# A change to a kernel

A Trainium2 kernel in Tile. Each change is traced through the code before it is run; then its result is given, and at the end why.

## The reference

~~~python
import numpy as np
import jax
import jax.numpy as jnp
def _softmax(x, axis=-1):
    return jax.nn.softmax(x, axis=axis)
def _gelu(x):
    return jax.nn.gelu(x, approximate=True)
def _silu(x):
    return jax.nn.silu(x)
def _sigmoid(x):
    return jax.nn.sigmoid(x)
def _layernorm(x, axis=-1, eps=1e-5):
    m = jnp.mean(x, axis=axis, keepdims=True)
    v = jnp.var(x, axis=axis, keepdims=True)
    return (x - m) / jnp.sqrt(v + eps)
def _scatter_add(tgt, idx, src, axis=0):
    return tgt.at[idx].add(src)
def _segment_sum(src, seg, n):
    return jax.ops.segment_sum(src, seg, n)
kernel_name = 'mk_adj_preln_d2_adj_512_f8782f'
def setup_inputs(seed: int = 0):
    np.random.seed(seed)
    _w = jnp.asarray
    def _rec_inputs():
        import jax
        import jax.numpy as jnp
        _gk = jax.random.key(seed)
        x = -0.0005207 + 1.001 * jax.random.normal(jax.random.fold_in(_gk, 1), (4096, 512), jnp.float32)
        _a = jax.random.bernoulli(jax.random.fold_in(_gk, 2), 0.000976562, (4096, 4096))
        _a = jnp.logical_or(_a, jnp.swapaxes(_a, -1, -2))
        _a = jnp.logical_or(_a, jnp.eye(4096, dtype=bool))
        adj = _a.astype(jnp.int32)
        return x, adj
    x, adj = _rec_inputs()
    def _L0_gnn_setup():
        import jax, jax.numpy as jnp
        import numpy as np
        N = 4096
        IN_FEAT = 512
        EMBED = 512
        HEADS = 8
        HEAD_DIM = EMBED // HEADS
        SCALING = HEAD_DIM ** (-0.5)
        key = jax.random.key(seed)
        ks = jax.random.split(key, 7)
        x = jax.random.normal(ks[0], (N, IN_FEAT), dtype=jnp.float32)
        adj = jax.random.randint(ks[1], (N, N), 0, 2, dtype=jnp.int32)
        s = 0.04
        WQ = jax.random.normal(ks[2], (EMBED, IN_FEAT), dtype=jnp.float32) * s
        WK = jax.random.normal(ks[3], (EMBED, IN_FEAT), dtype=jnp.float32) * s
        WV = jax.random.normal(ks[4], (EMBED, IN_FEAT), dtype=jnp.float32) * s
        we = jax.random.normal(ks[5], (1, HEAD_DIM), dtype=jnp.float32) * 0.1
        be = jnp.zeros((1,), dtype=jnp.float32)
        return {'x': x, 'adj': adj, 'WQ': WQ, 'WK': WK, 'WV': WV, 'we': we, 'be': be}
    _L0_gnn_all = _L0_gnn_setup()
    _L0_gnn_in = {k: v for k, v in _L0_gnn_all.items() if k in ('WQ', 'WK', 'WV', 'we', 'be', )}
    del _L0_gnn_all
    def _L1_gnn_setup():
        import jax, jax.numpy as jnp
        import numpy as np
        N, D_IN, D_OUT = (8192, 512, 512)
        key = jax.random.key(seed)
        ks = jax.random.split(key, 8)
        scale_in = 1.0 / np.sqrt(D_IN)
        scale_cat = 1.0 / np.sqrt(2 * D_OUT)
        return {'x': jax.random.normal(ks[0], (N, D_IN), dtype=jnp.float32), 'adj': jax.random.randint(ks[1], (N, N), 0, 2, dtype=jnp.int32), 'W_self': jax.random.uniform(ks[2], (D_IN, D_OUT), jnp.float32, -scale_in, scale_in), 'b_self': jax.random.uniform(ks[3], (D_OUT,), jnp.float32, -scale_in, scale_in), 'W_nb': jax.random.uniform(ks[4], (D_IN, D_OUT), jnp.float32, -scale_in, scale_in), 'b_nb': jax.random.uniform(ks[5], (D_OUT,), jnp.float32, -scale_in, scale_in), 'W_comb': jax.random.uniform(ks[6], (2 * D_OUT, D_OUT), jnp.float32, -scale_cat, scale_cat), 'b_comb': jax.random.uniform(ks[7], (D_OUT,), jnp.float32, -scale_cat, scale_cat)}
    _L1_gnn_all = _L1_gnn_setup()
    _L1_gnn_in = {k: v for k, v in _L1_gnn_all.items() if k in ('W_self', 'b_self', 'W_nb', 'b_nb', 'W_comb', 'b_comb', )}
    del _L1_gnn_all
    return {
        "x": x,
        "adj": adj,
        "L0_gnn_WQ": _L0_gnn_in["WQ"],
        "L0_gnn_WK": _L0_gnn_in["WK"],
        "L0_gnn_WV": _L0_gnn_in["WV"],
        "L0_gnn_we": _L0_gnn_in["we"],
        "L0_gnn_be": _L0_gnn_in["be"],
        "L1_gnn_W_self": _L1_gnn_in["W_self"],
        "L1_gnn_b_self": _L1_gnn_in["b_self"],
        "L1_gnn_W_nb": _L1_gnn_in["W_nb"],
        "L1_gnn_b_nb": _L1_gnn_in["b_nb"],
        "L1_gnn_W_comb": _L1_gnn_in["W_comb"],
        "L1_gnn_b_comb": _L1_gnn_in["b_comb"],
    }
def reference(x, adj, L0_gnn_WQ, L0_gnn_WK, L0_gnn_WV, L0_gnn_we, L0_gnn_be, L1_gnn_W_self, L1_gnn_b_self, L1_gnn_W_nb, L1_gnn_b_nb, L1_gnn_W_comb, L1_gnn_b_comb):
    import jax
    import jax.numpy as jnp
    def _L0_gnn_ref(x, adj, WQ, WK, WV, we, be):
        import jax, jax.numpy as jnp
        import numpy as np
        N = 4096
        IN_FEAT = 512
        EMBED = 512
        HEADS = 8
        HEAD_DIM = EMBED // HEADS
        SCALING = HEAD_DIM ** (-0.5)
        n = x.shape[0]
        Q = (x @ WQ.T).reshape(n, HEADS, HEAD_DIM).transpose(1, 0, 2)
        K = (x @ WK.T).reshape(n, HEADS, HEAD_DIM).transpose(1, 0, 2)
        V = (x @ WV.T).reshape(n, HEADS, HEAD_DIM).transpose(1, 0, 2)
        energy = Q @ we.T + be
        attn = jnp.einsum('hqd,hkd->hqk', Q, K) * SCALING + energy
        attn = attn + jnp.where(adj > 0, 0.0, -jnp.inf)
        attn = jax.nn.softmax(attn, axis=-1)
        hard = (attn == jnp.max(attn, axis=-1, keepdims=True)).astype(jnp.float32) / HEADS
        out = jnp.einsum('hqk,hkd->hqd', hard, V)
        return out.transpose(1, 0, 2).reshape(n, EMBED)
    def _L1_gnn_ref(x, adj, W_self, b_self, W_nb, b_nb, W_comb, b_comb):
        import jax, jax.numpy as jnp
        import numpy as np
        N, D_IN, D_OUT = (8192, 512, 512)
        mask = (adj > 0).astype(x.dtype)
        deg = jnp.sum(mask, axis=1, keepdims=True)
        agg = mask @ x / jnp.maximum(deg, 1.0)
        self_f = x @ W_self + b_self
        nb_f = agg @ W_nb + b_nb
        combined = jnp.concatenate([self_f, nb_f], axis=-1)
        out = combined @ W_comb + b_comb
        return jax.nn.relu(out)
    h = jnp.maximum(_layernorm(x, axis=-1), 0.0)
    x = x + _L0_gnn_ref(h, adj, L0_gnn_WQ, L0_gnn_WK, L0_gnn_WV, L0_gnn_we, L0_gnn_be)
    h = jnp.maximum(_layernorm(x, axis=-1), 0.0)
    x = x + _L1_gnn_ref(h, adj, L1_gnn_W_self, L1_gnn_b_self, L1_gnn_W_nb, L1_gnn_b_nb, L1_gnn_W_comb, L1_gnn_b_comb)
    return x
_drawn_inputs = setup_inputs
def setup_inputs(seed=0):
    import zlib
    import numpy as np
    out = dict(_drawn_inputs(seed))
    spreads = {}
    factors = {'L1_gnn_b_self': 8.0, 'L1_gnn_b_nb': 7.842, 'L1_gnn_b_comb': 4.748}
    for name, (base, spread) in spreads.items():
        noise = np.random.default_rng([zlib.crc32(name.encode()), seed]).standard_normal(out[name].shape)
        drawn = base * np.exp(spread * noise) if base else spread * noise
        out[name] = jnp.asarray(drawn.astype(out[name].dtype))
    for name, factor in factors.items():
        out[name] = (out[name] * factor).astype(out[name].dtype)
    return out
~~~

## The kernel

This version passes the check below. Parts that the changes do not touch are left out, as marked.

~~~python
from contextlib import ExitStack
import concourse.bass as bass
import concourse.tile as tile
from concourse import mybir
from concourse.bass import ds, ts
from concourse.masks import make_identity
from concourse._compat import with_exitstack
F32 = mybir.dt.float32
BF16 = mybir.dt.bfloat16
I32 = mybir.dt.int32
AF = mybir.ActivationFunctionType
ALU = mybir.AluOpType
AX = mybir.AxisListType
PSUM = bass.MemoryType.PSUM
DRAM = bass.MemoryType.DRAM
P = 128
D = 512
NC = D // P
H = 8
HD = D // H
# ... lines 21 to 23 left out
TIE = -(2.0**-25)
def layernorm(nc, pool, x, xn, n):
    st = pool.tile([P, n, 6], F32, tag="ln_st", name="ln_st")
# ... lines 27 to 69 left out
):
    nc = tc.nc
    N = x.shape[0]
    KT = N // P
    TB = 4
# ... lines 75 to 81 left out
    QCH = 1024
    dram = ctx.enter_context(tc.tile_pool(name="dram", bufs=1, space=DRAM))
# ... lines 84 to 94 left out
    with ExitStack() as l0:
# ... lines 96 to 99 left out
        with ExitStack() as pa:
# ... lines 101 to 103 left out
            psm = pa.enter_context(tc.tile_pool(name="psm", bufs=4, space=PSUM))
# ... lines 105 to 126 left out
            for b in range(NB):
# ... lines 128 to 140 left out
                for w_s, isq in ((wq_s, True), (wk_s, False)):
                    for e in range(NC):
                        pm = psm.tile([P, TB * P], F32, tag="pm", name="pm")
# ... lines 144 to 166 left out
                for t in range(TB):
                    pm = psm.tile([P, H, HD], F32, tag="pm", name="pv")
# ... lines 169 to 176 left out
                    for g in range(2):
                        dst = vS[:, b * TB + t] if g == 0 else vst[:, t]
# ... lines 179 to 196 left out
        with ExitStack() as pb:
            bp = pb.enter_context(tc.tile_pool(name="b", bufs=2))
            b3 = pb.enter_context(tc.tile_pool(name="b3", bufs=3))
# ... lines 200 to 202 left out
            def load_tile(g, qt):
# ... lines 204 to 208 left out
                for j in range(N // QCH):
                    at = b3.tile([P, QCH], I32, tag="adj", name="adj")
# ... lines 211 to 228 left out
            def compare(u, s, hf):
                S, m = u["S"][s], u["m"][s]
# ... lines 231 to 235 left out
            def scores(u, j):
                g, qt, pr = u["at"]
# ... lines 238 to 256 left out
            def rowmax(u, hf):
                for s in range(2):
                    S, m = u["S"][s], u["m"][s]
# ... lines 260 to 283 left out
            def values(u, k, hT):
                g, qt, pr = u["at"]
                s, gi = divmod(k, NG)
                if gi == 0:
                    u["av"] = ps_a.tile([P, 3 * HD], F32, tag="av", name="av")
                for i in range(G8):
                    kt = gi * G8 + i
                    nc.tensor.matmul(
                        u["av"],
                        hT[:, i, :],
                        vS[:, kt, 2 * pr + s].rearrange("p t d -> p (t d)"),
                        start=(kt == 0),
                        stop=(kt == KT - 1),
                    )
                if gi == NG - 1:
                    nc.vector.tensor_reduce(
                        u["o"][:, ts(2 * pr + s, HD)],
                        u["av"].rearrange("p (t d) -> p d t", t=3),
                        AX.X,
                        ALU.add,
                    )
                    if pr == 1 and s == 1:
                        xo = bp.tile([P, 2 * P], F32, tag="xo", name="xo")
                        nc.vector.scalar_tensor_tensor(
                            xo, u["o"], 1.0 / H, u["xg"], ALU.mult, ALU.add
                        )
                        nc.gpsimd.dma_start(x1_d[ts(qt, P), ts(g, 2 * P)], xo)
            tiles = [(g, qt) for g in range(2) for qt in range(KT)]
# ... lines 312 to 314 left out
            for ti in range(len(tiles) + 1):
                for pr in range(2):
                    u = None
                    if ti < len(tiles):
# ... lines 319 to 324 left out
                        u = {
                            "at": (g, qt, pr), "qT": qT, "xg": xg, "am": am, "o": o,
                            "S": [b3.tile([P, N], F32, tag="S", name="S") for _ in range(2)],
# ... lines 328 to 347 left out
                    if prev is not None:
                        values(prev, NK - 1, hT)
                        pg, pqt, ppr = prev["at"]
# ... lines 351 to 364 left out
    with ExitStack() as l1:
        rp = l1.enter_context(tc.tile_pool(name="l1res", bufs=1))
# ... lines 367 to 371 left out
        R = rp.tile([P, KT, D], F32, tag="R", name="R")
        with ExitStack() as pf:
            fp = pf.enter_context(tc.tile_pool(name="fold", bufs=1))
            pst = pf.enter_context(tc.tile_pool(name="pst1", bufs=2, space=PSUM))
            psm = pf.enter_context(tc.tile_pool(name="psm1", bufs=4, space=PSUM))
            wS = fp.tile([P, NC, D], F32, tag="wS", name="wS")
            wN = fp.tile([P, NC, D], F32, tag="wN", name="wN")
            bb = fp.tile([P, D], F32, tag="bb", name="bb")
            nc.sync.dma_start(bb, bcomb.rearrange("(o d) -> o d", o=1).to_broadcast([P, D]))
            with tc.tile_pool(name="foldtmp", bufs=1) as ft:
                for k, (wT, bias, dst) in enumerate(((wselfT, bself, wS), (wnbT, bnb, wN))):
                    wt = ft.tile([P, NC, D], F32, tag="wt", name="wt")
                    nc.sync.dma_start(wt, wT.rearrange("(c p) f -> p c f", p=P))
                    wc = ft.tile([P, NC, D], F32, tag="wc", name="wc")
# ... lines 386 to 391 left out
                    for i in range(NC):
                        pm = psm.tile([P, D], F32, tag="pm", name="pmw")
# ... lines 394 to 399 left out
                    pm = psm.tile([P, D], F32, tag="pm", name="pmb")
# ... lines 401 to 406 left out
            for qt in range(KT):
# ... lines 408 to 416 left out
                pg = psm.tile([P, D], F32, tag="pm", name="pg")
                pr_ = psm.tile([P, D], F32, tag="pm", name="pr")
# ... lines 419 to 425 left out
        with ExitStack() as pc:
            cp = pc.enter_context(tc.tile_pool(name="c", bufs=3))
            psc = pc.enter_context(tc.tile_pool(name="psc", bufs=2, space=PSUM))
            for qt in range(KT):
                mT = cp.tile([P, KT, P], BF16, tag="mT1", name="mT1")
                nc.sync.dma_start(mT, mT_d[qt])
                x1 = cp.tile([P, D], F32, tag="x1", name="x1")
# ... lines 433 to 441 left out
                nc.vector.scalar_tensor_tensor(
                    y, pa_, rdeg[:, qt : qt + 1], R[:, qt, :], ALU.mult, ALU.add
                )
                nc.vector.scalar_tensor_tensor(y, y, 0.0, x1, ALU.max, ALU.add)
# ... lines 446 to 448 left out
LIST = 24
LEV = 4
BINS = 32
META = 64
M_PEN = LIST
M_DEG = 2 * LIST
M_LN = M_DEG + 1
M_RD = M_LN + 2
# ... lines 457 to 465 stand in the diff
def stats_of(nc, pool, x, mv):
    st = pool.tile([P, 6], F32, tag="st_s", name="st_s")
    nc.vector.bn_stats(st, x)
    nc.vector.bn_aggr(mv, st)
def newton(nc, pool, v, r, n, steps):
    c = pool.tile([P, n], F32, tag="nw_c", name="nw_c")
    for _ in range(steps):
        nc.vector.tensor_tensor(c, r, r, ALU.mult)
        nc.vector.tensor_tensor(c, c, v, ALU.mult)
        nc.vector.tensor_scalar(c, c, -0.5, 1.5, ALU.mult, ALU.add)
        nc.vector.tensor_tensor(r, r, c, ALU.mult)
@with_exitstack
def sparse_path(
    ctx, tc, x, adj, wqT, wkT, wvT, we, be, wselfT, bself, wnbT, bnb, wcomb, bcomb, out
):
    nc = tc.nc
    N = x.shape[0]
    KT = N // P
# ... lines 484 to 494 stand in the diff
    identb = cp.tile([P, P], BF16, tag="sidb", name="sidb")
    beb = cp.tile([P, 1], F32, tag="sbe", name="sbe")
    hio = cp.tile([P, H], F32, tag="hio", name="hio")
    nc.gpsimd.iota(hio, [[1, H]], base=0, channel_multiplier=0, allow_small_or_imprecise_dtypes=True)
# ... lines 499 to 506 left out
    perm = cp.tile([P, KT], I32, tag="perm", name="perm")
    sidx = cp.tile([P, KT, LIST], I32, tag="sidx", name="sidx")
    smeta = cp.tile([P, KT, 8], F32, tag="smeta", name="smeta")
    cnts = cp.tile([P, KT], F32, tag="cnts", name="cnts")
    bb = cp.tile([P, D], F32, tag="sbb", name="sbb")
    wp = ctx.enter_context(tc.tile_pool(name="sw", bufs=1))
    EARLY_V = list(range(1, KT - 1, 2))
    late_v = [t for t in range(KT) if t not in EARLY_V]
    RING = 3
    room = wp.tile([P, KT * D], F32, tag="hT_R", name="hTall")
    def hT(t):
        k = RING + late_v0.index(t) if t in late_v0 else EARLY_V.index(t) % RING
        return room[:, ts(k, D)].rearrange("p (c q) -> p c q", q=P)
    late_v0 = list(late_v)
    spare = room[:, (RING + len(late_v)) * D :]
    ws = {}
    def load_w(name, w, tag):
# ... lines 524 to 530 stand in the diff
    with ExitStack() as pa:
        pa.enter_context(tc.manual_schedule())
        lp = pa.enter_context(tc.tile_pool(name="sl", bufs=1))
        li = pa.enter_context(ExitStack())
        ap = li.enter_context(tc.tile_pool(name="sa", bufs=2))
        l3 = pa.enter_context(ExitStack())
        a3 = l3.enter_context(tc.tile_pool(name="sa3", bufs=4))
        pst = pa.enter_context(tc.tile_pool(name="spst", bufs=2, space=PSUM))
        psm = pa.enter_context(tc.tile_pool(name="spsm", bufs=4, space=PSUM))
        psw = pa.enter_context(tc.tile_pool(name="spsw", bufs=2, space=PSUM))
        XB = 4
        st = [dict() for _ in range(KT)]
# ... lines 543 to 546 left out
        def load_adj(t):
            halves = []
            for j in range(2):
                k = (2 * t + j) % 7
                if k < 4:
                    at = a3.tile([P, N // 2], I32, tag="adjt", name="adjt")
                else:
                    at = spare[:, ts(k - 4, N // 2)].bitcast(I32)
# ... lines 555 to 557 left out
        def no_self(t):
            j, c = divmod(t * P, N // 2)
            blk = st[t]["adj"][j][:, c : c + P]
            st[t]["own"] = ap.tile([P, P], I32, tag="own", name="own", bufs=3)
# ... lines 562 to 593 left out
        zero = lp.tile([P, D], F32, tag="s0", name="s0")
        nc.gpsimd.memset(zero, 0.0)
        top = lp.tile([P, KT, LIST], F32, tag="top", name="top")
        degs = lp.tile([P, KT, 2], F32, tag="degs", name="degs")
        selfs = lp.tile([P, KT], F32, tag="selfs", name="selfs")
        slot0 = lp.tile([P, KT], F32, tag="slot0", name="slot0")
        tri = lp.tile([P, P], BF16, tag="tri", name="tri")
        onesb = lp.tile([P, P], BF16, tag="onesb", name="onesb")
        binv = lp.tile([P, BINS, KT], F32, tag="binv", name="binv")
# ... lines 603 to 610 stand in the diff
            nc.gpsimd.iota(
                slot0, [[P, KT]], base=-N, channel_multiplier=1,
                allow_small_or_imprecise_dtypes=True,
            )
# ... lines 615 to 653 left out
        def stats(t):
# ... lines 655 to 671 left out
        def norm(t):
            hn = ap.tile([P, D], F32, tag="hn", name="hn")
# ... lines 674 to 677 left out
            st[t]["hn"] = hn
        def turned(t):
            pt = pst.tile([P, NC, P], F32, tag="pt", name="pt")
            for c in range(NC):
                nc.tensor.transpose(pt[:, c, :], st[t]["hn"][:, ts(c, P)], ident)
            st[t]["pt"] = pt
        def turned_copy(t):
            nc.scalar.copy(hT(t), st[t]["pt"])
        def keys(t):
            st[t]["pk"] = psm.tile([P, D], F32, tag="pm", name="pk")
            project(st[t]["pk"], hT(t), ws["wk"])
        def keys_out(t):
            ks = ap.tile([P, D], F32, tag="ks", name="ks")
            nc.vector.scalar_tensor_tensor(
                ks.rearrange("p (h d) -> p h d", h=H),
# ... lines 693 to 699 stand in the diff
            return pv
# ... lines 701 to 707 stand in the diff
            nc.gpsimd.dma_start(W_d[ts(t, P), :], ww)
        def top24(dst, src, w1, w2):
            nc.vector.max(dst[:, 0:8], src)
            nc.vector.match_replace(w1, dst[:, 0:8], src, 0.0)
            nc.vector.max(dst[:, 8:16], w1)
            nc.vector.match_replace(w2, dst[:, 8:16], w1, 0.0)
            nc.vector.max(dst[:, 16:24], w2)
# ... lines 715 to 719 left out
        NBM = 8
        def decode(t0, n):
            W = n * LIST
            src = top[:, t0 : t0 + n, :].rearrange("p t l -> p (t l)")
            nc.vector.tensor_reduce(flag_col(), top[:, t0 : t0 + n, LIST - 1], AX.X, ALU.max)
# ... lines 725 to 734 left out
            pb = lp.tile([P, NBM * LIST], I32, tag="d_pb", name="d_pb")[:, :W]
# ... lines 736 to 759 left out
            mt = meta[:, t0 : t0 + n, :]
# ... lines 761 to 764 left out
            z = lp.tile([P, NBM, LIST], F32, tag="d_z", name="d_z")[:, :n]
            nc.vector.tensor_scalar(z, lf, 0.0, float(N + 1), ALU.is_le, ALU.mult)
            nc.vector.scalar_tensor_tensor(
                mt[:, :, 1:LIST], lf[:, :, 0 : LIST - 1], -1.0, z[:, :, 0 : LIST - 1],
                ALU.add, ALU.add,
            )
            rd = mt[:, :, M_RD]
            sf = selfs[:, t0 : t0 + n]
            nc.vector.tensor_tensor(rd, mt[:, :, M_DEG], sf, ALU.add)
            nc.vector.tensor_scalar(rd, rd, 1.0, None, ALU.max)
            nc.vector.reciprocal(rd, rd)
            nc.vector.tensor_tensor(mt[:, :, M_RD + 1], rd, sf, ALU.mult)
            yield
            yield
            nc.gpsimd.tensor_tensor(mt[:, :, 0], slot0[:, t0 : t0 + n], sf, ALU.mult)
            nc.gpsimd.tensor_scalar(mt[:, :, 0], mt[:, :, 0], float(N), None, ALU.add)
            pen = mt[:, :, M_PEN : M_PEN + LIST]
# ... lines 782 to 788 stand in the diff
                step(t, *args)
        for t in range(XB):
            stats(t)
        deviations(0)
        norm(0)
        turned(0)
        for t in range(XB, 2 * XB - 1):
            stats(t)
        decoding = None
        def decode_some(n):
            for _ in range(n):
                next(decoding, None)
        FROM_X = KT // 2
        for t in range(KT):
# ... lines 803 to 809 stand in the diff
            on(masks, t, 0)
            on(turned_copy, t)
            on(masks, t, 1)
            on(of_self, t)
            on(norm, t + 1)
            on(keys_out, t - 1)
            if t - 1 in EARLY_V:
                values_out(t - 1, st[t - 1]["pv"], ap, nc.gpsimd)
            on(words_out, t - 2)
            on(pack, t - 1)
            on(keys, t)
            if t in EARLY_V:
                st[t]["pv"] = values(t, psm)
            on(turned, t + 1)
# ... lines 824 to 827 left out
            on(words_top, t - 2)
            on(stats, t + 2 * XB - 1)
            if t % XB == 0 and t + XB < KT:
                deviations(t + XB)
            if t - 1 in BATCHES[1:]:
                if decoding:
                    decode_some(99)
                k = BATCHES.index(t - 1)
                decoding = decode(BATCHES[k - 1], BATCHES[k] - BATCHES[k - 1])
            if decoding:
                decode_some(2 if t < 28 else 4)
        load_w("wq", wqT, "w_a")
# ... lines 840 to 847 stand in the diff
        l3.close()
        fo = pa.enter_context(tc.tile_pool(name="sfo", bufs=3))
        def more_values(n):
            for t in late_v[:n]:
                values_out(t, values(t, psm), fo, nc.scalar)
            del late_v[:n]
# ... lines 854 to 858 left out
        rank = rk.tile([P, KT], I32, tag="rank", name="rank")
        nc.vector.tensor_scalar(rank, degc, float(BINS - 1), None, ALU.min)
        nc.vector.tensor_copy(degc, rank)
        oh = rk.tile([P, BINS, KT], BF16, tag="r_oh", name="r_oh")
        nc.vector.tensor_tensor(
            oh, degc.unsqueeze(1).to_broadcast([P, BINS, KT]), binv, ALU.is_equal
# ... lines 865 to 869 left out
        pts = [psm.tile([P, HF], F32, tag="pm", name="r_pt") for k in range(2)]
# ... lines 871 to 873 left out
        pps = [psm.tile([P, HF], F32, tag="pm", name="r_pp") for k in range(2)]
# ... lines 875 to 916 left out
        pp = psm.tile([P, 2, KT], F32, tag="pm", name="r_pm")
# ... lines 918 to 928 left out
        nc.vector.scalar_tensor_tensor(perm, pp[:, 1, :], float(P), p0, ALU.mult, ALU.add)
    with ExitStack() as pb:
        gp = pb.enter_context(tc.tile_pool(name="sg", bufs=4))
        bp = pb.enter_context(tc.tile_pool(name="sb", bufs=2))
# ... lines 933 to 945 stand in the diff
            new = nc.gpsimd.indirect_dma_start(
                out=dst, out_offset=bass.IndirectOffsetOnAxis(ap=perm[:, r : r + 1], axis=0),
                in_=src, in_offset=None,
            )
            for old in puts:
                tc.declare_no_dep(new.ins, old.ins, reason="disjoint rows")
            puts.append(new)
            last[0] = new
        puts, last = [], [None]
        gap = cp.tile([P, 1], F32, tag="gap", name="gap")
        def transposed(src):
            pt = pst.tile([P, NC, P], F32, tag="tr", name="tr")
            for c in range(NC):
                nc.tensor.transpose(pt[:, c, :], src[:, ts(c, P)], ident)
# ... lines 960 to 967 stand in the diff
        def query_norm(r):
            s = st[r]
            nc.scalar.copy(smeta[:, r, :], s["km"][:, D + M_DEG : D + M_DEG + 8])
            s["hq"] = bp.tile([P, D], F32, tag="hn", name="hq")
# ... lines 972 to 975 left out
        def query_turn(r):
            st[r]["hqp"] = transposed(st[r]["hq"])
        def query_copy(r):
            s = st[r]
            s["hqT"] = bp.tile([P, NC, P], F32, tag="hqT", name="hqT")
            nc.scalar.copy(s["hqT"], s["hqp"])
        def query(r):
            s = st[r]
            s["q"] = psq.tile([P, D], F32, tag="q", name="q")
            project(s["q"], s["hqT"], ws["wq"])
        def key_gathers(r):
            S = CAPS[r]
            tiles = [(st[r]["km"][:, 0:D].unsqueeze(1), 0, 1)]
# ... lines 989 to 1007 stand in the diff
                    pr[:, :g, :], s["q"].unsqueeze(1).to_broadcast([P, g, D]), kk, ALU.mult
                )
                nc.vector.tensor_reduce(
                    sc[:, g0 : g0 + g, :],
                    pr[:, :g, :].rearrange("p g (h d) -> p g h d", h=H), AX.X, ALU.add,
                )
            s["sc"] = sc
        def winners(r):
            s = st[r]
            S = CAPS[r]
            sc = s["sc"]
            idf = s["km"][:, D : D + LIST]
            pen = s["km"][:, D + M_PEN : D + M_PEN + LIST]
            nc.vector.tensor_tensor(
                sc[:, :S, :], sc[:, :S, :], pen[:, :S].unsqueeze(2).to_broadcast([P, S, H]),
                ALU.add,
            )
            m = bp.tile([P, H], F32, tag="m", name="m")
            nc.vector.tensor_reduce(
                m, sc[:, :S, :].rearrange("p s h -> p h s"), AX.X, ALU.max
            )
            nc.vector.tensor_tensor(
# ... lines 1030 to 1035 stand in the diff
                sc[:, :S, :], sc[:, :S, :], idf[:, :S].unsqueeze(2).to_broadcast([P, S, H]),
                ALU.mult,
            )
            win = bp.tile([P, H], F32, tag="win", name="win")
# ... lines 1040 to 1046 stand in the diff
        def layer1_stats(r):
# ... lines 1048 to 1054 stand in the diff
            nc.vector.tensor_scalar(v, mv[:, 1:2], EPS, None, ALU.add)
            rs = bp.tile([P, 1], F32, tag="rs1", name="rs1")
            nc.scalar.activation(rs, v, AF.Sqrt)
            s.update(xo=xo, mv=mv, v=v, rs=rs)
        def layer1_norm(r):
            s = st[r]
            xo, mv, v, rs = (s[k] for k in ("xo", "mv", "v", "rs"))
            nc.vector.reciprocal(rs, rs)
# ... lines 1063 to 1069 stand in the diff
            st[r]["hnp"] = transposed(st[r]["hn"])
        def layer1_copy(r):
            s = st[r]
            s["hT1"] = bp.tile([P, NC, P], F32, tag="hT1", name="hT1")
            nc.scalar.copy(s["hT1"], s["hnp"])
        def layer1(r):
            s = st[r]
            for k, w in (("pg", wN), ("pr", wS)):
                s[k] = psm.tile([P, D], F32, tag="pm", name=k)
                project(s[k], s["hT1"], w)
        def layer1_move(r):
            s = st[r]
            s["gs"] = bp.tile([P, D], F32, tag="gs", name="gs")
# ... lines 1083 to 1100 stand in the diff
                )
                nc.sync.dma_start(
                    F[:, ds((2 * k + 1) * NC, NC), :],
                    wcomb[ts(k, D), :].rearrange("(c p) f -> p c f", p=P),
                )
                for c in range(NC):
# ... lines 1107 to 1134 stand in the diff
            for r in range(DENSE):
                gather(wg[:, r, :], W_d[:, :], perm[:, r : r + 1])
            return wg
        def dense_turn(wg):
            wT = wp.tile([P, 2, DENSE, P], I32, tag="w_a", name="wT")
            for a in range(0, DENSE, 2):
                pt = pst.tile([P, NC, P], F32, tag="tr", name="tr")
                for h in range(2):
                    for b in range(2):
                        nc.tensor.transpose(pt[:, 2 * h + b, :], wg[:, a + b, ts(h, P)], ident)
                nc.vector.tensor_copy(
# ... lines 1146 to 1220 stand in the diff
    r = 0
    while r < KT:
        e = r
        while e < KT and CAPS[e] == CAPS[r]:
            e += 1
        nc.vector.tensor_scalar(
            over[:, r:e], smeta[:, r:e, 0], float(CAPS[r] - 1), 256.0, ALU.is_gt, ALU.mult
        )
        r = e
    nc.vector.tensor_scalar(cnts, cnts, float(H), 256.0, ALU.not_equal, ALU.mult)
    nc.vector.tensor_tensor(over, over, cnts, ALU.max)
    nc.vector.tensor_tensor(over, over, flags, ALU.max)
    with tc.tile_pool(name="spsf", bufs=1, space=PSUM) as psf:
        fm = fp.tile([P, 1], F32, tag="fm", name="fm")
        nc.vector.tensor_reduce(fm, over, AX.X, ALU.max)
        nc.vector.tensor_scalar(fm, fm, 256.0, None, ALU.is_ge)
# ... lines 1237 to 1241 left out
    with ExitStack() as pd:
        dp = pd.enter_context(tc.tile_pool(name="sd", bufs=4))
        gp = pd.enter_context(tc.tile_pool(name="sdg", bufs=3))
# ... lines 1245 to 1249 left out
        def dense_mask(s):
            mk = gp.tile([P, 2, DENSE, P], F32, tag="mk", name="mk")
            nc.vector.tensor_scalar(
                mk.rearrange("p h b q -> p (h b q)").bitcast(I32),
                wT.rearrange("p h b q -> p (h b q)"), 22 - s, 0x40000000,
# ... lines 1255 to 1257 left out
        def dense_keys(s):
            gk = gp.tile([P, 2, D], F32, tag="gk", name="gk")
            nc.scalar.dma_start(
                gk, G_d[ds(s * SEG, SEG), :].rearrange("(h p) f -> p h f", p=P)
            )
            keys[s] = gk
        def dense_sum(s):
            todo = [(h, r) for h in range(2) for r in range(DENSE)]
            if s == NPL - 1:
                todo.sort(key=lambda hr: hr[1])
            for h, r in todo:
                nc.tensor.matmul(
# ... lines 1270 to 1281 stand in the diff
        def put():
            put_rows(out[:, :], *done.pop(0))
        def total(g, n):
            acc = dp.tile([P, D], F32, tag="acc", name="acc", bufs=2)
            nc.vector.tensor_reduce(
                acc, g[:, 0:n, :].rearrange("p n f -> p f n"), AX.X, ALU.add
            )
            return acc
        def halved(g, n):
            while n > 1:
# ... lines 1292 to 1335 left out
def kernel_body(tc, *args):
    left = sparse_path(tc, *args)
# ... lines 1338 to 1343 left out
        nc.dram_tensor(n, a.shape, mybir.dt.from_np(a.dtype), kind="ExternalInput").ap()
# ... lines 1345 to 1369 left out
~~~

## The check

Each version is built for the chip and then run in the instruction-level simulator with its race detector on. The run must end, and the outputs must be finite and agree with the reference within bounds. A version can fail by a data race, a semaphore race, a deadlock, NaN or inf, wrong values, a read of memory that it has not written, or a refusal by the build. The simulator fills memory that was never written with NaN and refuses most reads of bytes that still belong to an earlier tile. Tile gives a tile its slot at its first write; tiles of one tag take their slots in the order in which the code first writes them, while other ready work may be reordered; a deadlock over slots is found when the kernel is built.

## Change 1, to the kernel above

~~~diff
--- before.py
+++ after.py
@@ -457,9 +457,13 @@
 ROW = D + META
 M_X = ROW
 ROWX = ROW + D
+VKX = D + ROWX
 CAPS = (24, 15, 14, 13, 12, 12, 12, 11, 11, 11, 10, 10, 10, 10, 9, 9,
         9, 9, 9, 8, 8, 8, 8, 8, 7, 7, 7, 7, 6, 6, 6, 5)
 GRP = 4
+VTILE = 16
+LISTV = CAPS[VTILE]
+FIRST = 7
 GMAX = 10
 DENSE = 8
 MAGIC = 0x5F3759DF
@@ -484,11 +488,10 @@
     TB = 2
     NB = KT // TB
     dram = ctx.enter_context(tc.tile_pool(name="sdram", bufs=1, space=DRAM))
-    K_d = dram.tile([N + P, ROWX], F32, tag="K_d", name="K_d")
-    V_d = dram.tile([N * H, HD], F32, tag="V_d", name="V_d")
+    K_d = dram.tile([N + P, VKX], F32, tag="K_d", name="K_d")
     G_d = dram.tile([N + P, D], F32, tag="G_d", name="G_d")
     W_d = dram.tile([N, SEG], F32, tag="W_d", name="W_d")
-    X1_d = dram.tile([N, D], F32, tag="X1_d", name="X1_d")
+    X1_d = dram.tile([N, 2, D], F32, tag="X1_d", name="X1_d")
     cp = ctx.enter_context(tc.tile_pool(name="sconst", bufs=1))
     ident = cp.tile([P, P], F32, tag="sid", name="sid")
     make_identity(nc, ident)
@@ -524,7 +527,6 @@
         t = wp.tile([P, NC, D], F32, tag=tag, name=name)
         nc.sync.dma_start(t, w.rearrange("(c p) f -> p c f", p=P))
         ws[name] = t
-    V_w = V_d.rearrange("(n h) d -> n (h d)", h=H)
     def project(dst, h, w):
         for c in range(NC):
             nc.tensor.matmul(dst, h[:, c, :], w[:, c, :], start=(c == 0), stop=(c == NC - 1))
@@ -603,8 +605,8 @@
         pio = lp.tile([P, P], F32, tag="pio", name="pio")
         pcol = lp.tile([P, 1], F32, tag="pcol", name="pcol")
         def pads():
-            for c in range(0, ROWX, D):
-                w = min(D, ROWX - c)
+            for c in range(0, VKX, D):
+                w = min(D, VKX - c)
                 nc.gpsimd.dma_start(K_d[N : N + P, c : c + w], zero[:, 0:w])
             nc.gpsimd.dma_start(G_d[N : N + P, :], zero)
         def tables():
@@ -693,7 +695,7 @@
                 st[t]["pk"].rearrange("p (h d) -> p h d", h=H), HD**-0.5,
                 web.unsqueeze(1).to_broadcast([P, H, HD]), ALU.mult, ALU.add,
             )
-            nc.gpsimd.dma_start(K_d[ts(t, P), 0:D], ks)
+            nc.gpsimd.dma_start(K_d[ts(t, P), D : 2 * D], ks)
         def values(t, ps):
             pv = ps.tile([P, D], F32, tag="pm", name="pv")
             project(pv, hT(t), ws["wv"])
@@ -701,7 +703,7 @@
         def values_out(t, pv, pool, eng):
             vs = pool.tile([P, D], F32, tag="gs", name="vs")
             nc.scalar.activation(vs, pv, AF.Copy, scale=1.0 / H)
-            eng.dma_start(V_w[ts(t, P), :], vs)
+            return eng.dma_start(K_d[ts(t, P), 0:D], vs)
         def words_out(t):
             ww = ap.tile([P, SEG], F32, tag="ww", name="ww")
             nc.scalar.copy(ww, st[t]["pw"])
@@ -782,7 +784,7 @@
             nc.gpsimd.tensor_scalar(pen, mt[:, :, 0:LIST], float(N), NEG, ALU.is_ge, ALU.mult)
             nc.gpsimd.tensor_scalar(pen, pen, beb, None, ALU.add)
             nc.gpsimd.dma_start(
-                K_d[ds(t0 * P, n * P), D:ROW].rearrange("(t p) f -> p t f", p=P), mt
+                K_d[ds(t0 * P, n * P), 2 * D : D + ROW].rearrange("(t p) f -> p t f", p=P), mt
             )
         def on(step, t, *args):
             if 0 <= t < KT:
@@ -803,7 +805,7 @@
             on(load_x, t + 2 * XB)
             on(load_adj, t + 2)
             if t < FROM_X:
-                nc.sync.dma_start(K_d[ts(t, P), M_X:ROWX], st[t]["x"])
+                nc.sync.dma_start(K_d[ts(t, P), D + M_X : VKX], st[t]["x"])
             if t == 3:
                 nc.scalar.dma_start(beb, be.rearrange("(o d) -> o d", o=1).to_broadcast([P, 1]))
             on(no_self, t + 1)
@@ -840,8 +842,10 @@
         for b in range(4):
             n = (KT - FROM_X) * P // 4
             nc.sync.dma_start(
-                K_d[ds(FROM_X * P + b * n, n), M_X:ROWX], x[ds(FROM_X * P + b * n, n), :]
-            )
+                K_d[ds(FROM_X * P + b * n, n), D + M_X : VKX], x[ds(FROM_X * P + b * n, n), :]
+            )
+        for t in late_v[6:]:
+            nc.sync.dma_start(K_d[ts(t, P), 0:D], zero)
         nc.sync.dma_start(bb, bcomb.rearrange("(o d) -> o d", o=1).to_broadcast([P, D]))
         for b, bias in zip(bcs, (bself, bnb)):
             nc.sync.dma_start(b, bias.rearrange("(c p) -> p c", p=P))
@@ -933,13 +937,18 @@
         xp = pb.enter_context(tc.tile_pool(name="sbx", bufs=8))
         psq = pb.enter_context(tc.tile_pool(name="spsq", bufs=2, space=PSUM))
         pst = pb.enter_context(tc.tile_pool(name="spst2", bufs=2, space=PSUM))
-        psm = pb.enter_context(tc.tile_pool(name="spsm2", bufs=4, space=PSUM))
+        psm = pb.enter_context(tc.tile_pool(name="spsm2", bufs=3, space=PSUM))
+        psk = pb.enter_context(tc.tile_pool(name="spsk", bufs=1, space=PSUM))
         pb.enter_context(tc.manual_schedule())
-        def gather(dst, src, idx):
+        def gather(dst, src, idx, at=0):
             last[0] = nc.gpsimd.indirect_dma_start(
                 out=dst, out_offset=None, in_=src,
-                in_offset=bass.IndirectOffsetOnAxis(ap=idx, axis=0),
-            )
+                in_offset=bass.IndirectOffsetOnAxis(ap=idx, axis=0), element_offset=at,
+            )
+            if at:
+                for w in written:
+                    tc.declare_no_dep(last[0].ins, w.ins, reason="other columns")
+        written = []
         def put_rows(dst, r, src):
             if puts and puts[-1] is last[0]:
                 nc.gpsimd.memset(gap, 0.0)
@@ -960,8 +969,15 @@
             return pt
         st = [dict() for _ in range(KT)]
         def rows(r):
-            km = xp.tile([P, ROWX], F32, tag="km", name="km", bufs=8)
-            gather(km, K_d[:, :], perm[:, r : r + 1])
+            if r in wide:
+                k = OWNS - 1 - fused.index(r) % OWNS
+                own = big[:, OWN0 + k * VKX : OWN0 + (k + 1) * VKX]
+                gather(own, K_d[:, :], perm[:, r : r + 1])
+                km = own[:, D:VKX]
+                st[r]["own"] = own
+            else:
+                km = xp.tile([P, ROWX], F32, tag="km", name="km", bufs=8)
+                gather(km, K_d[:, :], perm[:, r : r + 1], D)
             st[r].update(km=km, xg=km[:, M_X:ROWX])
         def lists(r):
             nc.vector.tensor_copy(sidx[:, r, :], st[r]["km"][:, D : D + LIST])
@@ -989,19 +1005,35 @@
             todo = []
             for g0 in range(1, S, GRP):
                 g = min(GRP, S - g0)
+                if r in fused:
+                    kv = big[:, ds((g0 - 1) * 2 * D, g * 2 * D)].rearrange(
+                        "p (g d) -> p g d", d=2 * D
+                    )
+                    for i in range(g):
+                        todo.append((kv[:, i, :], K_d[:, :], sidx[:, r, g0 + i : g0 + i + 1]))
+                    tiles.append((kv[:, :, D:], g0, g))
+                    continue
                 kg = gp.tile([P, GRP, D], F32, tag="kg", name="kg")
                 for i in range(g):
-                    todo.append((kg[:, i, :], K_d[:, :], sidx[:, r, g0 + i : g0 + i + 1]))
+                    todo.append((kg[:, i, :], K_d[:, :], sidx[:, r, g0 + i : g0 + i + 1], D))
                 tiles.append((kg[:, :g, :], g0, g))
             st[r]["kg"] = tiles
             return todo
         def value_gathers(r):
             s = st[r]
-            s["o"] = xp.tile([P, D], F32, tag="o", name="o", bufs=2)
-            return [(s["o"][:, ts(h, HD)], V_d[:, :], s["vi"][:, h : h + 1]) for h in range(H)]
+            s["o"] = xp.tile([P, D], F32, tag="o", name="o", bufs=3)
+            return [(s["o"][:, ts(h, HD)], V_h, s["vi"][:, h : h + 1]) for h in range(H)]
+        V_h = K_d.rearrange("n (a d) -> (n a) d", d=HD)
+        def own_values(r):
+            s = st[r]
+            s["o"] = xp.tile([P, D], F32, tag="o", name="o", bufs=3)
+            if r in wide:
+                nc.scalar.copy(s["o"], s["own"][:, 0:D])
+            else:
+                gather(s["o"], K_d[:, :], perm[:, r : r + 1])
         def scores(r):
             s = st[r]
-            sc = bp.tile([P, LIST, H], F32, tag="sc", name="sc")
+            sc = bp.tile([P, LIST, H], F32, tag="sc", name="sc", bufs=1)
             for kk, g0, g in s["kg"]:
                 pr = bp.tile([P, GRP, D], F32, tag="pr", name="pr", bufs=1)
                 nc.vector.tensor_tensor(
@@ -1030,6 +1062,18 @@
                 sc[:, :S, :], sc[:, :S, :], m.unsqueeze(1).to_broadcast([P, S, H]), ALU.subtract
             )
             scf = sc[:, :S, :].rearrange("p s h -> p (s h)")
+            if r in fused:
+                best = psk.tile([P, LISTV, H], F32, tag="best", name="best")[:, :S, :]
+                bf = best.rearrange("p s h -> p (s h)")
+                nc.vector.tensor_scalar(bf, scf, TIE, None, ALU.is_ge)
+                for k in range(1, S):
+                    nc.vector.copy_predicated(
+                        s["o"].rearrange("p (h d) -> p h d", h=H),
+                        best[:, k, :].bitcast(I32).unsqueeze(2).to_broadcast([P, H, HD]),
+                        big[:, ds((k - 1) * 2 * D, D)].rearrange("p (h d) -> p h d", h=H),
+                    )
+                nc.vector.tensor_reduce(cnts[:, r : r + 1], bf, AX.X, ALU.add)
+                return
             nc.vector.tensor_scalar(scf, scf, TIE, None, ALU.is_ge)
             nc.vector.tensor_reduce(cnts[:, r : r + 1], scf, AX.X, ALU.add)
             nc.vector.tensor_tensor(
@@ -1040,7 +1084,7 @@
             nc.vector.tensor_reduce(
                 win, sc[:, :S, :].rearrange("p s h -> p h s"), AX.X, ALU.add
             )
-            nc.vector.tensor_scalar(win, win, float(N - 1), float(H), ALU.min, ALU.mult)
+            nc.vector.tensor_scalar(win, win, float(N - 1), float(VKX // HD), ALU.min, ALU.mult)
             vi = xp.tile([P, H], I32, tag="vi", name="vi")
             nc.vector.tensor_tensor(vi, win, hio, ALU.add)
             s["vi"] = vi
@@ -1048,7 +1092,7 @@
             s = st[r]
             xo = xp.tile([P, D], F32, tag="xo", name="xo", bufs=2)
             nc.vector.tensor_tensor(xo, s["xg"], s["o"], ALU.add)
-            nc.sync.dma_start(X1_d[ts(r, P), :], xo)
+            nc.sync.dma_start(X1_d[ts(r, P), 0, :], xo)
             mv = bp.tile([P, 2], F32, tag="mv1", name="mv1")
             stats_of(nc, bp, xo, mv)
             v = bp.tile([P, 1], F32, tag="v1", name="v1")
@@ -1063,7 +1107,7 @@
             newton(nc, bp, v, rs, 1, 1)
             nb = bp.tile([P, 1], F32, tag="nb1", name="nb1")
             nc.vector.scalar_tensor_tensor(nb, mv[:, 0:1], -1.0, rs, ALU.mult, ALU.mult)
-            hn = bp.tile([P, D], F32, tag="hn1", name="hn1")
+            hn = bp.tile([P, D], F32, tag="hn1", name="hn1", bufs=3)
             nc.scalar.activation(hn, xo, AF.Relu, bias=nb, scale=rs)
             s["hn"] = hn
         def layer1_turn(r):
@@ -1083,18 +1127,17 @@
             nc.scalar.copy(s["gs"], s["pg"])
         def layer1_out(r):
             s = st[r]
-            own = bp.tile([P, D], F32, tag="own", name="own", bufs=1)
+            own = bp.tile([P, D], F32, tag="own", name="own")
             nc.vector.scalar_tensor_tensor(
                 own, s["pg"], smeta[:, r, M_RD + 1 - M_DEG : M_RD + 2 - M_DEG], bb,
                 ALU.mult, ALU.add,
             )
-            nc.vector.tensor_tensor(R[:, r, :], s["pr"], own, ALU.add)
+            nc.vector.tensor_tensor(own, s["pr"], own, ALU.add)
+            nc.sync.dma_start(X1_d[ts(r, P), 1, :], own)
         def scatter(r):
             put_rows(G_d[:, :], r, st[r]["gs"])
             st[r] = None
-        F = None
         def load_fold():
-            F = wp.tile([P, 4 * NC + 2, D], F32, tag="hT_R", name="sF")
             for k, wT in enumerate((wselfT, wnbT)):
                 nc.sync.dma_start(
                     F[:, ds(2 * k * NC, NC), :], wT.rearrange("(c p) f -> p c f", p=P)
@@ -1107,28 +1150,25 @@
                     nc.vector.tensor_copy(
                         F[:, 4 * NC + k, ts(c, P)], bcs[k][:, c : c + 1].to_broadcast([P, P])
                     )
-            return F
-        folded = [None, None]
-        def fold(k):
-            folded[k] = []
-            wc = F[:, ds((2 * k + 1) * NC, NC), :]
-            for i in range(NC):
+        folded = []
+        def fold(*parts):
+            for k, i, pm in folded:
+                if i < NC:
+                    nc.scalar.copy((wS, wN)[k][:, i, :], pm)
+                else:
+                    nc.vector.tensor_tensor(bb, pm, bb, ALU.add)
+            folded.clear()
+            for k, i in parts:
                 pm = psm.tile([P, D], F32, tag="pm", name="pmw")
-                project(pm, F[:, ds(2 * k * NC, NC), ts(i, P)], wc)
-                folded[k].append(pm)
-        def fold_copy(k):
-            for i, pm in enumerate(folded[k]):
-                nc.scalar.copy((wS, wN)[k][:, i, :], pm)
-            folded[k] = psm.tile([P, D], F32, tag="pm", name="pmb")
-            project(
-                folded[k], F[:, 4 * NC + k, :].rearrange("p (c q) -> p c q", q=P),
-                F[:, ds((2 * k + 1) * NC, NC), :],
-            )
-        def fold_bias(k):
-            nc.vector.tensor_tensor(bb, folded[k], bb, ALU.add)
+                if i < NC:
+                    left = F[:, ds(2 * k * NC, NC), ts(i, P)]
+                else:
+                    left = F[:, 4 * NC + k, :].rearrange("p (c q) -> p c q", q=P)
+                project(pm, left, F[:, ds((2 * k + 1) * NC, NC), :])
+                folded.append((k, i, pm))
         between = {
-            2: [(fold, 0)], 3: [(fold_copy, 0)], 4: [(fold_bias, 0), (fold, 1)],
-            5: [(fold_copy, 1)], 6: [(fold_bias, 1)],
+            2: [(0, 0), (0, 1), (0, 2)], 3: [(0, 3), (1, 0), (1, 1)],
+            4: [(1, 2), (1, 3), (0, NC)], 5: [(1, NC)], 6: [],
         }
         def dense_words():
             wg = bp.tile([P, DENSE, SEG], F32, tag="pr", name="wg", bufs=1)
@@ -1146,75 +1186,124 @@
                     wT[:, :, a : a + 2, :], pt.rearrange("p (h b) q -> p h b q", h=2)
                 )
             return wT
-        def on(step, r):
-            if 0 <= r < KT:
-                return step(r)
+        fused, apart = list(range(VTILE, KT)), list(range(VTILE))
+        turns = apart[:FIRST]
+        left, last_tiles, m = apart[FIRST:], fused[-3:], KT - FIRST - 3
+        n = m - len(left)
+        for k in range(m):
+            f = (k + 1) * n // m
+            turns.append(fused[f - 1] if f > k * n // m else left.pop(0))
+        turns += last_tiles
+        pos = {r: p for p, r in enumerate(turns)}
+        OWN0 = (LISTV - 1) * 2 * D
+        OWNS = (KT * D - OWN0) // VKX
+        wide = [r for r in fused if r not in last_tiles]
+        plan = {k: {} for k in ("value", "stats", "turn", "layer1", "move")}
+        ready, tail = [], []
+        for r in turns:
+            p = pos[r]
+            if r in fused:
+                ready.append((p + 1, p, r))
+            else:
+                v = p + 3 if p + 2 > FIRST and turns[p + 2] in apart else p + 2
+                plan["value"][r] = v
+                ready.append((v + 1, p, r))
+        i = 0
+        while ready:
+            ripe = sorted(e for e in ready if e[0] <= i)
+            for e in ripe[: 2 if i >= KT - 4 else 1]:
+                ready.remove(e)
+                r = e[2]
+                plan["stats"][r] = i
+                plan["turn"][r] = t = i if i >= KT - 1 else i + 1
+                if t + 1 < KT:
+                    plan["layer1"][r] = t + 1
+                    plan["move"][r] = t + 2
+                else:
+                    tail.append(r)
+            i += 1
+        def on(step, i):
+            if 0 <= i < KT:
+                return step(turns[i])
             return []
-        LAST = {
-            "value": {KT - 1: KT},
-            "stats": {KT - 1: KT + 1},
-            "turn": {KT - 3: KT, KT - 2: KT + 1, KT - 1: KT + 1},
-            "copy": {KT - 3: KT + 1, KT - 2: KT + 2, KT - 1: KT + 3},
-            "layer1": {
-                KT - 5: KT, KT - 4: KT + 1, KT - 3: KT + 2, KT - 2: KT + 2, KT - 1: KT + 3
-            },
-            "move": {
-                KT - 5: KT + 1, KT - 4: KT + 2, KT - 3: KT + 3, KT - 2: KT + 3, KT - 1: KT + 4
-            },
-        }
-        def late(step, kind, i, lag):
+        def late(step, kind, i):
             out_ = []
-            for r in range(KT):
-                if LAST[kind].get(r, r + lag) == i:
+            for r in turns:
+                if plan[kind].get(r) == i:
                     out_ += step(r) or []
             return out_
-        for i in range(-5, KT + 5):
+        big = None
+        for i in range(-5, KT + 1):
             if i == 1:
-                F = load_fold()
+                big = wp.tile([P, KT * D], F32, tag="hT_R", name="big")
+                F = big[:, 0 : (4 * NC + 2) * D].rearrange("p (c f) -> p c f", f=D)
+                load_fold()
             if i == 3:
                 wS = wp.tile([P, NC, D], F32, tag="w_b", name="swS")
                 wN = bp.tile([P, NC, D], F32, tag="swN", name="swN", bufs=1)
-            if i == 7:
-                R = wp.tile([P, KT, D], F32, tag="hT_R", name="sR")
             if i == KT:
-                late(layer1_stats, "stats", i, 3)
-            a, b = on(key_gathers, i), late(value_gathers, "value", i, 2)
+                late(layer1_stats, "stats", i)
+                late(layer1_norm, "stats", i)
+            a, b = on(key_gathers, i), late(value_gathers, "value", i)
             while a or b:
                 for q, n in ((a, max(1, round(len(a) / max(1, len(b))))), (b, 1)):
                     for g in q[:n]:
                         gather(*g)
                     del q[:n]
             on(rows, i + 5)
+            late(layer1_move, "move", i)
             on(query_copy, i + 2)
-            late(layer1_copy, "copy", i, 5)
-            late(layer1_move, "move", i, 7)
-            if i >= KT:
-                late(layer1_out, "move", i, 7)
-            if i != KT:
-                late(layer1_stats, "stats", i, 3)
+            late(layer1_copy, "layer1", i)
+            if 0 <= i < KT and turns[i] in fused:
+                own_values(turns[i])
+            if i == KT:
+                late(layer1_out, "move", i)
+            else:
+                late(layer1_stats, "stats", i)
             on(query_norm, i + 4)
             on(query, i + 1)
-            late(layer1, "layer1", i, 6)
-            if i == KT + 3:
-                wT = dense_turn(wg)
+            if i in between:
+                fold(*between[i])
+            late(layer1, "layer1", i)
             if i in (-1, 0):
                 n = 5 if i < 0 else KT
                 for t in late_v[:n]:
-                    values_out(t, values(t, psm), bp, nc.sync)
+                    written.append(values_out(t, values(t, psm), bp, nc.sync))
                 del late_v[:n]
-            for step, k in between.get(i, ()):
-                step(k)
             on(scores, i)
             if i < KT:
-                late(layer1_out, "move", i, 7)
-            late(scatter, "move", i, 7)
-            if i == KT + 1:
+                late(layer1_out, "move", i)
+            late(scatter, "move", i)
+            if i < KT:
+                on(winners, i)
+                late(layer1_norm, "stats", i)
+            on(query_turn, i + 3)
+            if i < KT:
+                late(layer1_turn, "turn", i)
+            on(lists, i + 4)
+        hTs = gp.tile([P, GRP, NC, P], F32, tag="kg", name="hTs")
+        gss = gp.tile([P, GRP, D], F32, tag="kg", name="gss")
+        for k, r in enumerate(tail):
+            s = st[r]
+            if plan["turn"][r] == KT:
+                layer1_turn(r)
+            s["hT1"] = hTs[:, k]
+            nc.scalar.copy(s["hT1"], s["hnp"])
+            s["pg"] = psm.tile([P, D], F32, tag="pm", name="pg")
+            project(s["pg"], s["hT1"], wN)
+            if k == 1:
                 wg = dense_words()
-            on(winners, i)
-            late(layer1_norm, "stats", i, 3)
-            on(query_turn, i + 3)
-            late(layer1_turn, "turn", i, 4)
-            on(lists, i + 4)
+            s["gs"] = gss[:, k]
+            nc.scalar.copy(s["gs"], s["pg"])
+            put_rows(G_d[:, :], r, s["gs"])
+        for k, r in enumerate(tail):
+            s = st[r]
+            s["pr"] = psm.tile([P, D], F32, tag="pm", name="pr")
+            project(s["pr"], s["hT1"], wS)
+            if k == 0:
+                wT = dense_turn(wg)
+            s["pg"] = s["gs"]
+            layer1_out(r)
     fl = ExitStack()
     fp = fl.enter_context(tc.tile_pool(name="sfl", bufs=1))
     over = fp.tile([P, KT], F32, tag="over", name="over")
@@ -1270,12 +1359,17 @@
                     dacc[r], masks[s][:, h, r, :], keys[s][:, h, :],
                     start=(s == 0 and h == 0), stop=(s == NPL - 1 and h == 1),
                 )
+        x1r = wp.tile([P, KT * D], F32, tag="hT_R", name="x1r")
+        XS = KT // 2
         def load_x1(r):
-            x1 = dp.tile([P, D], F32, tag="x1", name="x1", bufs=9)
-            nc.sync.dma_start(x1, X1_d[ts(r, P), :])
+            k = x1n[0] % XS
+            x1n[0] += 1
+            x1 = x1r[:, ts(k, 2 * D)].rearrange("p (a f) -> p a f", a=2)
+            nc.sync.dma_start(x1, X1_d[ts(r, P), :, :])
             return x1
+        x1n = [0]
         def finish(r, acc, by, x1):
-            y = R[:, r, :]
+            x1, y = x1[:, 0, :], x1[:, 1, :]
             nc.vector.scalar_tensor_tensor(y, acc, by, y, ALU.mult, ALU.add)
             nc.vector.scalar_tensor_tensor(y, y, 0.0, x1, ALU.max, ALU.add)
             done.append((r, y))
~~~

### Trace

1. Hunks in order.
 - Constants: VKX = 512+1088 = 1600, VTILE 16, LISTV = CAPS[16] = 9, FIRST 7.
 - DRAM: V_d is folded into K_d (V in columns 0:512, K and meta after it); X1_d gains a second half.
 - `V_w` removed; `pads` covers 1600 columns; keys, meta and x stores shift by D; `late_v[6:]` rows get zero V.
 - PSUM: `psm` 4→3 bufs, new `psk` 1. `gather` gains `element_offset` and `declare_no_dep` against `written`.
 - `rows`, `key_gathers`, `own_values`, `winners`: a fused path in `big` (tag hT_R). `o` 3 bufs, `sc` 1, `hn1` 3, `own` 2.
 - `layer1_out` stores to X1_d; `fold` rewritten; new `turns`/`plan`; new loop and tail.
 - Dense part: `x1r` replaces R and the x1 tiles.

2. Addressing. K gathers pass D: km reads columns 512..1600, kg reads 512..1024. For the last pad row, 512+1088 ends exactly at 1600. V_h splits a row into 1600/64 = 25 pieces; `win` is multiplied by `VKX // HD` = 25 and `hio` adds 0..7, so columns 0..511, which are V. Meta at `2 * D : D + ROW` is 1024..1088, and x at `D + M_X` is 1088..1600. All agree.

3. Unwritten V. Can a gather read V before it is stored? EARLY_V has 15 tiles, `late_v` 17; the zero store covers 11. The calls of `more_values` are left out; 5 are stored at i=-1 and the rest at i=0. Gathers that use V start with `value_gathers` at i=2 and wide `rows` at i=3, with offset 0, so their dependencies on the stores stand. Gathers with the offset touch only columns from 512 up, so the waived dependency concerns disjoint bytes. Pads write all 1600 columns. Closed.

4. Turns by hand. m=22, n=13: after seven apart tiles come 9 apart and 13 fused (16..28), then 29, 30, 31. Fused positions: 8, 10, 12, 13, 15, 17, 18, 20, 22, 23, 25, 27, 28, then 29-31. Stats iterations for the wide ones: 10, 12, 14, 16, 17, 19, 21, 22, 24, 26, 27, 28, 29.

5. Own slots. OWN0 = 8192, OWNS = 8192//1600 = 5, ending at 16192 of 16384. Is a slot refilled before its last read (`xg` in `layer1_stats`)? Refill happens at position-5: the sixth fused at i=12 after stats 10; the seventh at 13 after 12; eighth 15 after 14; ninth 17 after 16; tenth 18 after 17; eleventh 20 after 19; twelfth 22 after 21; thirteenth 23 after 22. Each is strictly later. kv needs at most 8*1024 = 8192 elements, so it does not meet the own slots. F takes 9216 elements and overlaps only slot 0, first filled at i=10, after the fold ends at i=6. Closed, by one iteration.

6. PSUM. 2+2+3+1 = 8 banks. `layer1` allocates pg and pr before the previous pair's `layer1_out`: four live in program order with three slots. Is this a deadlock? The unchanged code already has S=24, hence six kg tiles on four slots, all gathered before `scores` frees them, so an engine may stall while another runs ahead. PE stalls on pr until VectorE's `layer1_out`, which stands behind `layer1_stats` and scores(i), and q(i) was projected one iteration earlier. No cycle in the steady state.

7. The end, where two stats fall at i=28 and 29. layer1 at i=30 handles positions 24 and 27, so pr27 needs pg24, freed by `layer1_out` at i=31. Before it VectorE runs scores(30), winners and norm(30), `layer1_stats(31)` and scores(31). query(31) stands before layer1 at i=30 on PE, so q exists. ScalarE reads pg24 and pg27 at i=31, then stalls in `layer1_copy` for transposes behind pr27; VectorE's path to `layer1_out` does not need that ScalarE work, as the reciprocal of rs comes after it. At i=31 pr28 likewise waits for `layer1_out(26)` at i=32; norm(31) before it needs hn slots freed by the transposes of i=30, which precede pr28. Closed.

8. hn1: at i=29 a fourth tile waits for the turn of position 24, which PE issues without needing later ScalarE work. `o` with three buffers: the position 13 copy waits for the stats of 9 in the same iteration, on VectorE, and those need only earlier gathers; 18, 23 and 28 repeat this. `sc` lives only from scores to winners. Closed.

9. Fold. i=2 projects three tiles, i=3 copies them and projects three, i=4 and 5 likewise; wN is complete at i=5 before its first layer1, and both bias adds to bb are done at i=6 before the first `layer1_out`. wS and wN are created at i=3 before the copies. Values hold.

10. Fused winners. `best` is 9*8*4 = 288 bytes in PSUM, written by VectorE as fp32, legal. `copy_predicated` takes one PSUM operand, the mask, as int32 bits of 1.0 or 0.0; data and output are in SBUF. `o` starts as own V (slot 0), and the other slots overwrite where best is 1. A tie still shows in `cnts`. The early return skips `vi`, and fused tiles have no value plan.

11. Tail. Positions 29, 30, 31: hTs and gss hold four each, and kg is 2048 elements, matching. pg slots are freed by the gs copies; `layer1_out` then reads gs. wg uses `pr` after the last scores. Closed.

12. Dense. x1r gives 16 slots of 1024 elements = 16384, exact. A reload after 16 loads must stand after the put of that row; those calls are left out. Formerly nine buffers served, so 16 gives slack. SBUF growth of some 5 KiB in pb's pools cannot be summed from the printed lines.

13. The riskiest new accesses are the own-slot refills, closed by the one-iteration margin of step 5, and the three-slot psm at the tail, closed by step 7. Remaining doubt is the unseen space total and the waived dependencies. The forecast is a pass.

Verdict before the run: it passes the check (chance of passing: 73 in 100).

### Result

The version passed the check. It also gave the right result on a Trainium2 chip.

## Why change 1 passed

A near version gave wrong values:

~~~text
output 0 (4096, 512): relative error 4.277e-01 (under 2e-2 is asked for); farthest at (3555, 221): -3.7480545043945312 for 2.764705181121826
~~~

From that version to this one:

~~~diff
--- before.py
+++ after.py
@@ -970,5 +970,5 @@
         st = [dict() for _ in range(KT)]
         def rows(r):
-            if r in fused:
+            if r in wide:
                 k = OWNS - 1 - fused.index(r) % OWNS
                 own = big[:, OWN0 + k * VKX : OWN0 + (k + 1) * VKX]
@@ -1028,5 +1028,8 @@
             s = st[r]
             s["o"] = xp.tile([P, D], F32, tag="o", name="o", bufs=3)
-            nc.scalar.copy(s["o"], s["own"][:, 0:D])
+            if r in wide:
+                nc.scalar.copy(s["o"], s["own"][:, 0:D])
+            else:
+                gather(s["o"], K_d[:, :], perm[:, r : r + 1])
         def scores(r):
             s = st[r]
@@ -1186,13 +1189,14 @@
         fused, apart = list(range(VTILE, KT)), list(range(VTILE))
         turns = apart[:FIRST]
-        left, last, m = apart[FIRST:], fused[-3:], KT - FIRST - 3
+        left, last_tiles, m = apart[FIRST:], fused[-3:], KT - FIRST - 3
         n = m - len(left)
         for k in range(m):
             f = (k + 1) * n // m
             turns.append(fused[f - 1] if f > k * n // m else left.pop(0))
-        turns += last
+        turns += last_tiles
         pos = {r: p for p, r in enumerate(turns)}
         OWN0 = (LISTV - 1) * 2 * D
         OWNS = (KT * D - OWN0) // VKX
+        wide = [r for r in fused if r not in last_tiles]
         plan = {k: {} for k in ("value", "stats", "turn", "layer1", "move")}
         ready, tail = [], []
~~~

The easiest place to break is the ring of own-row slots in `big`. `OWNS` is (16384 - 8192)//1600 = 5. `rows` refills a slot five turns ahead, and `layer1_stats` reads `s["xg"]`, a view of that slot, one to three iterations after the turn. Inside one iteration `on(rows, i + 5)` is issued before `late(layer1_stats, "stats", i)`, so a refill must fall in a later iteration than that read. This rule comes from the code.

`if r in wide:` keeps it. Only tiles 16 to 28 use the ring, and all eight refills come one or two iterations after the read. The last three tiles take their own `km` buffer and a separate gather into `o`.

The near version used `if r in fused:`. Turns 29, 30 and 31 then refilled at i = 24, 25 and 26 the slots of turns 22, 23 and 25, whose stats stand at 24, 26 and 27. Each refill came before the read in program order, so `xo` took another tile's x: finite and ordered, hence wrong values and no race.

Three tiles are 384 of 4096 rows. Swapping independent rows there gives about sqrt(2 × 384/4096) = 0.43, near the message's 4.277e-01 (an estimate). The rename of `last` is inert: `gather` and `put_rows` use only `last[0]`.

The trace in hindsight. The forecast was right. Step 5 decided it: its eight pairs of refill and stats recount exactly, from 12 after 10 to 23 after 22, and step 4 rightly lists thirteen wide tiles. The trace did not say that turns 29 to 31 would break the ring if they joined it.

Step 9 is false in a detail: "4 and 5 likewise" claims three projections at i=5, where `between` holds only `(1, NC)`. The orders it concludes still hold.

Step 3 rested partly on the left-out `more_values` calls, step 12 on the left-out reload and put calls and on a space total that could not be formed. The pass settles these for this version, along with the three-slot `psm` question of steps 6 and 7. The chip run gave the right result too.

To carry over. When a reordered schedule reuses slots that are indexed by hand inside one large tile, list for every tile, the last ones included, the iteration of the refill and of the last read, and compare their program order within an iteration.
